# A change to a kernel

A Trainium2 kernel in raw Bass. Each change is traced through the code before it is run; then its result is given, and at the end why.

## The inputs

The reference program's inputs, by name, type and shape:

~~~text
L0_attn_x: float32 [2, 2048, 256]
L0_attn_Wq: float32 [256, 256]
L0_attn_bq: float32 [256]
L0_attn_Wk: float32 [256, 256]
L0_attn_bk: float32 [256]
L0_attn_Wv: float32 [256, 256]
L0_attn_bv: float32 [256]
L0_attn_Wo: float32 [256, 256]
L0_attn_bo: float32 [256]
L0_ffn_gamma_x: float32 [256]
L0_ffn_gamma_slot: float32 [256]
L0_ffn_slot_embeds: float32 [8, 128, 256]
L0_ffn_w1: float32 [256, 1024]
L0_ffn_w2: float32 [1024, 256]
L0_c: float32 [2, 256]
L0_wmod: float32 [256, 1536]
L1_attn_ln_gamma: float32 [256]
L1_attn_ln_beta: float32 [256]
L1_attn_W_in: float32 [256, 1160]
L1_attn_b_in: float32 [1160]
L1_attn_A_log: float32 [8]
L1_attn_D_skip: float32 [8]
L1_attn_dt_bias: float32 [8]
L1_attn_W_out: float32 [512, 256]
L1_attn_b_out: float32 [256]
L1_ffn_gate_w: float32 [16, 256]
L1_ffn_Wg: float32 [16, 512, 256]
L1_ffn_Wu: float32 [16, 512, 256]
L1_ffn_Wd: float32 [16, 256, 512]
L1_ffn_Ws_g: float32 [512, 256]
L1_ffn_Ws_u: float32 [512, 256]
L1_ffn_Ws_d: float32 [256, 512]
L1_c: float32 [2, 256]
L1_wmod: float32 [256, 1536]
~~~

## The kernel

This version passes the check below. Parts that the changes do not touch are left out, as marked.

~~~python
import concourse.bass as bass
from concourse import mybir
from contextlib import ExitStack
F32 = mybir.dt.float32
BF16 = mybir.dt.bfloat16
I32 = mybir.dt.int32
ALU = mybir.AluOpType
FR = mybir.dt.float32r
ACT = mybir.ActivationFunctionType
AX = mybir.AxisListType.X
P = 128
B, T, C = 2, 2048, 256
CH = C // P
NTB = T // P
NT = B * NTB
GT = 4
GW = GT * P
NG = NTB // GT
NMOD = 6
SA, CA, GA, SB, CB, GB = range(NMOD)
# ... lines 21 to 23 left out
E, SL = 8, 128
NS = E * SL
CREDIT = 1
USED = []
def setup(nc, ctx):
    def sb(name, shape, dt=F32):
        return ctx.enter_context(nc.sbuf_tensor(name, shape, dt))
# ... lines 31 to 40 left out
def over(row, n):
    return row.unsqueeze(1).to_broadcast([row.shape[0], n, row.shape[-1]])
# ... lines 43 to 71 left out
def attention(nc, m, w):
    scale = float(C) ** -0.5
    with ExitStack() as ctx:
        sb, ps, sem = setup(nc, ctx)
# ... lines 76 to 87 left out
        RING = 3
# ... lines 89 to 91 left out
        gamma, junk, ss = sb("b_gamma", [P, C]), sb("b_junk", [P, C], BF16), sb("b_ss", [P, E])
# ... lines 93 to 104 left out
        rows = [vals0[0:B, GT + k, :] for k in range(GT)] + [vals1[0:B, GT + k, :] for k in range(2)]
# ... lines 106 to 112 left out
        pS = ps("b_pS", [P, T])
# ... lines 114 to 124 left out
        ROWS = [(b, it) for b in range(B) for it in reversed(range(NTB))]
# ... lines 126 to 131 left out
        GROUPS = [(b, g) for b in range(B) for g in reversed(range(NG))]
# ... lines 133 to 158 left out
        at = {j: i for i, j in enumerate(jobs)}
# ... lines 160 to 163 left out
        def tile(p):
            b, g = GROUPS[p]
            return b * NTB + g * GT
# ... lines 167 to 175 left out
        def mod(i, which):
# ... lines 177 to 208 left out
        def _(pool):
# ... lines 210 to 219 left out
            def power(p):
                group = slice(tile(p), tile(p) + GT)
# ... lines 222 to 232 left out
            for p in range(NGR):
                group = slice(tile(p), tile(p) + GT)
# ... lines 235 to 254 left out
        def _(pe):
# ... lines 256 to 259 left out
            def modulation(job):
                l, b, c = MODS[job[1]]
                dst = free(job)
# ... lines 263 to 270 left out
            def key_in_query(job):
                dst = free(job)
# ... lines 273 to 294 left out
            def turn(job):
                _, p, o = job
                dst = free(job)
# ... lines 298 to 303 left out
            def query(job):
                _, p, o = job
                dst, cols = free(job), slice(slot(p) * GW, (slot(p) + 1) * GW)
# ... lines 307 to 311 left out
            def value(job):
                _, p, o = job
                dst, b = free(job), GROUPS[p][0]
# ... lines 315 to 321 left out
            def scores(n):
# ... lines 323 to 332 left out
                for g in range(blocks[n]):
                    w = width(n, g)
                    dst = pS[:, bank[n] + g * GW:bank[n] + g * GW + w]
# ... lines 336 to 344 left out
            def transposes(job):
                _, n, g = job
                dst = free(job)
# ... lines 348 to 351 left out
            def weighted(job):
# ... lines 353 to 356 left out
                r, total = prob[job] % RING, nkeys[ROWS[n][1]]
# ... lines 358 to 378 left out
        def _(act):
# ... lines 380 to 417 left out
            def exps(n):
# ... lines 419 to 423 left out
                nc.scalar.activation(pr[:, n % 2, 0:w], pS[:, bank[n]:bank[n] + w], ACT.Exp, bias=nmax[:, n % 2:n % 2 + 1], scale=scale,
                                     accum_out=esum[:, n % 2:n % 2 + 1]).then_inc(s["exp_done"], 1)
# ... lines 426 to 463 left out
        def _(dve):
# ... lines 465 to 482 left out
            def key_part(p):
                dst = along[:, tile(p):tile(p) + GT]
# ... lines 485 to 547 left out
            def stats(p):
                group = slice(tile(p), tile(p) + GT)
# ... lines 550 to 633 left out
def soft_mixture(nc, m, w):
    with ExitStack() as ctx:
        sb, ps, sem = setup(nc, ctx)
        gx, sl, junk = m.mod[:, 1, GA, :], m.mod[:, 0, GA, :], m.mod[:, 0, GA, :]
# ... lines 638 to 658 left out
        hid = work[:].rearrange("p s n -> p (s n)").rearrange("p (t n) -> p t n", n=512)
# ... lines 660 to 699 left out
        at = {k: n for n, k in enumerate(seq)}
# ... lines 701 to 779 left out
        def _(dve):
# ... lines 781 to 800 left out
            def rows(b, g):
# ... lines 802 to 1004 left out
        def _(act):
# ... lines 1006 to 1015 left out
            def exps(b, et):
# ... lines 1017 to 1020 left out
                nc.scalar.activation(work[:, et % 2], pL[:], ACT.Exp, bias=nmax[:, et % 2:et % 2 + 1],
                                     accum_out=esum[:, et % 2:et % 2 + 1]).then_inc(s["exp_done"], 1)
# ... lines 1023 to 1273 left out
def decays(nc, m, w):
    with ExitStack() as ctx:
        sb, ps, sem = setup(nc, ctx)
# ... lines 1277 to 1328 left out
        def _(dve):
# ... lines 1330 to 1370 left out
            nc.vector.tensor_tensor(b2[:], b2[:], bh[:].bitcast(F32), ALU.subtract).then_inc(s["b1"], 1)
            dve.wait_ge(s["b1"], 1)
            nc.vector.tensor_scalar(bh[:], bh[:].bitcast(F32), m.ident[:, 0:1], None, ALU.mult).then_inc(s["b2"], 1)
# ... lines 1374 to 1398 left out
EX = 16
FE = 512
FT = FE // P
CAP = T * 2 // EX
ROW = C + EX
RX = B * EX
BITS = 30
RADIX = 16
HB = 4
def state_space(nc, m, w):
    with ExitStack() as ctx:
        sb, ps, sem = setup(nc, ctx)
# ... lines 1411 to 1417 left out
        by_tile = spare[:, 0, 0:2 * P].rearrange("p (u k) -> p u k", u=2)
# ... lines 1419 to 1425 left out
        pz, px, pbc, pbt, py, pi, pst, pyT = [ps("g_p" + n, [P, 512]) for n in ("z", "x", "bc", "bt", "y", "i", "st", "yT")]
        po = pyT[:, 0:C]
# ... lines 1428 to 1430 left out
        mn, sm, ex = sb("h_mn", [P, 2, 1]), sb("h_sm", [P, 2, 1]), sb("h_ex", [P, 2, EX])
        pT, pg, pS = pi[:, 0:CH * P], py[:, 0:EX], pst[:, 0:P]
# ... lines 1433 to 1443 left out
        NJ = NTB * B
# ... lines 1445 to 1448 left out
        def _(sp):
# ... lines 1450 to 1461 left out
            def rows(r):
                sp.wait_ge(s["sc_done"], r + 1)
                sp.dma_start(m.rows.rearrange("(t p) c -> p t c", p=P)[:, tile(r), :], hx[:, r % HB]).then_inc(rows_out[r % HB], 16)
# ... lines 1465 to 1467 left out
            for dst, src in ((m.wg, w["Ws_gT"]), (m.wu, w["Ws_uT"]), (m.wd, w["Ws_dT"])):
                sp.dma_start(dst[:], src.rearrange("(h p) n -> p h n", p=P)).then_inc(s["shared_in"], 16)
# ... lines 1470 to 1475 left out
            for q in range(HB):
                sp.wait_ge(rows_out[q], 16 * NJ // HB)
        @block.gpsimd
        def _(pool):
            def products(n):
                b = n % B
                pool.wait_ge(s["xs_copied"], n + 1)
                pool.wait_ge(cs_in[b], (n // B + 1) * 48)
                pool.wait_ge(s["y_ready"], max(n - 1, 0))
                nc.gpsimd.tensor_tensor(heads(dtx[:, b]), heads(xs[:, b]), wide(cs[:, b, 0]), ALU.mult).then_inc(s["dtx_done"], 1)
                pool.wait_ge(s["st_ready"], max(n - 1, 0))
                nc.gpsimd.tensor_tensor(heads(xw[:, b]), heads(xs[:, b]), wide(cs[:, b, 1]), ALU.mult).then_inc(s["xw_done"], 1)
                pool.wait_ge(s["t2_done"], max(n - 1, 0))
                nc.gpsimd.tensor_tensor(heads(xD[:, b]), heads(xs[:, b]), wide(dskip[:]), ALU.mult).then_inc(s["xD_done"], 1)
# ... lines 1490 to 1506 left out
        def _(act):
            def high(n):
                if n >= 2:
                    act.wait_ge(s["ip_ready"], n - 1)
                nc.scalar.copy(uh[:, n % B], m.uT[:, :, tile(n) * P:(tile(n) + 1) * P]).then_inc(s["uh_done"], 1)
# ... lines 1512 to 1520 left out
            def y_high(n):
                act.wait_ge(s["yT_ready"], n + 1)
                act.wait_ge(s["o_ready"], n)
# ... lines 1524 to 1537 left out
            def copy_turned(r):
                act.wait_ge(s["hT_ready"], r + 1)
                nc.scalar.copy(m.hT[:, :, tile(r) * P:(tile(r) + 1) * P],
                               pT.rearrange("p (k t) -> p k t", k=CH)).then_inc(s["hT_copied"], 1)
            def weights(r):
                act.wait_ge(s["mn_done"], r + 1)
                act.wait_ge(s["sc_done"], max(r - 1, 0))
                act.wait_ge(s["bt2_done"], max(r - 1, 0))
                nc.scalar.activation(ex[:, r % 2], pg, ACT.Exp, bias=mn[:, r % 2], scale=-1.0,
                                     accum_out=sm[:, r % 2]).then_inc(s["ex_done"], 1)
# ... lines 1548 to 1554 stand in the diff
            decay(0)
            act.wait_ge(s["zeroed"], 1)
            evacuate(0)
            by_state(0)
# ... lines 1559 to 1578 left out
        def _(dve):
            nc.vector.memset(bc, 0.0).then_inc(s["zeroed"], 1)
            nc.vector.memset(H[:], 0.0)
            nc.vector.memset(by_tile, 0.0)
            def low(n):
# ... lines 1584 to 1586 left out
                nc.vector.tensor_tensor(ul[:, n % B], m.uT[:, :, tile(n) * P:(tile(n) + 1) * P], uh[:, n % B].bitcast(F32),
                                        ALU.subtract).then_inc(s["ul_done"], 1)
# ... lines 1589 to 1595 left out
            def weigh(n):
# ... lines 1597 to 1599 left out
                nc.vector.tensor_tensor(mt, le[:, n % B], over(gm[:, n % B], HEADS), ALU.mult).then_inc(s["m_done"], 1)
# ... lines 1601 to 1606 left out
            def y_low(n):
                dve.wait_ge(s["yh_done"], n + 1)
                nc.vector.tensor_tensor(yl[:].rearrange("p k t -> p (k t)"), pyT[:],
                                        yh[:].rearrange("p k t -> p (k t)").bitcast(F32), ALU.subtract).then_inc(s["yl_done"], 1)
# ... lines 1611 to 1615 left out
            def sums(n):
                b = n % B
                dve.wait_ge(s["y_ready"], n + 1)
                dve.wait_ge(s["xD_done"], n + 1)
                nc.vector.tensor_tensor(xD[:, b], py[:], xD[:, b], ALU.add).then_inc(s["t2_done"], 1)
                dve.wait_ge(s["t2_done"], n + 1)
                nc.vector.tensor_tensor(y[:, b], y[:, b], xD[:, b], ALU.add).then_inc(s["y_done"], 1)
            def finish(n):
                xt = m.x[:, tile(n), :]
                dve.wait_ge(s["o_ready"], n + 1)
                nc.vector.tensor_tensor(xt, xt, po, ALU.add).then_inc(s["x_done"], 1)
# ... lines 1627 to 1634 left out
            def normalise(r):
# ... lines 1636 to 1638 left out
                nc.vector.scalar_tensor_tensor(out=row, in0=m.x[:, tile(r), :], scalar=mv[:, r % 2, 0:1], in1=m.mod[:, r % B, CB, :],
                                               op0=ALU.subtract, op1=ALU.mult).then_inc(s["scaled"], 1)
                dve.wait_ge(s["scaled"], r + 1)
                dve.wait_ge(s["powed"], r + 1)
                nc.vector.scalar_tensor_tensor(out=row, in0=row, scalar=rs[:, r % 2], in1=m.mod[:, r % B, SB, :],
                                               op0=ALU.mult, op1=ALU.add).then_inc(s["normed"], 1)
            def least_logit(r):
                dve.wait_ge(s["lg_ready"], r + 1)
                dve.wait_ge(s["ex_done"], max(r - 1, 0))
                nc.vector.tensor_reduce(mn[:, r % 2], pg, AX, ALU.min).then_inc(s["mn_done"], 1)
            def shares(r):
                dve.wait_ge(s["ex_done"], r + 1)
                nc.vector.reciprocal(sm[:, r % 2], sm[:, r % 2]).then_inc(s["rc_done"], 1)
                dve.wait_ge(s["rc_done"], r + 1)
# ... lines 1653 to 1659 stand in the diff
            masked(0)
            for n in range(LAST):
                if is_job(n - 2):
                    variance(n - 2)
# ... lines 1664 to 1683 left out
                if is_job(n):
                    sums(n)
# ... lines 1686 to 1690 left out
        def _(pe):
# ... lines 1692 to 1720 left out
            def states(n):
# ... lines 1722 to 1729 left out
                pe.wait_ge(s["s_copied"], max((n - 5) // B, 0))
# ... lines 1731 to 1741 left out
            def outputs(n):
# ... lines 1743 to 1747 left out
                last.then_inc(s["o_ready"], 1)
            def turn_rows(r):
                pe.wait_ge(s["normed"], r + 1)
                pe.wait_ge(s["hT_copied"], r)
                pe.wait_ge(s["t1_done"], min(r + 4, NJ))
# ... lines 1753 to 1755 left out
            def logits(r):
# ... lines 1757 to 1760 left out
                pe.wait_ge(s["t2_done"], min(r + 4, NJ))
                for k in range(CH):
                    last = nc.tensor.matmul(pg, m.hT[:, k, tile(r) * P:(tile(r) + 1) * P], minus_gw[:, k, :],
                                            start=k == 0, stop=k == CH - 1)
                last.then_inc(s["lg_ready"], 1)
            def by_expert(u):
                pe.wait_ge(s["bt2_done"], (u + 1) * B)
                pe.wait_ge(s["s_copied"], u)
                pe.wait_ge(s["h_done"], min(B * u + 7, NJ))
                nc.tensor.transpose(pS, by_tile[:, u % 2, :], m.ident[:]).then_inc(s["s_ready"], 1)
# ... lines 1771 to 1794 left out
                    by_expert((n - 6) // B)
def shared_and_choice(nc, m, w, out):
    with ExitStack() as ctx:
# ... lines 1798 to 1814 stand in the diff
        dmask = sb("j_dmask", [P, 8])
        mk = sb("j_mk", [P, NQ, 8, 2 * RADIX])
        red = sb("j_red", [P, NQ, 2 * RADIX])
        ix = sb("j_ix", [P, NQ, RADIX])
        rows = sb("j_rows", [2 * RX, P])
        pg, pu, po = ps("i_pg", [P, 2, GW]), ps("i_pu", [P, 2, GW]), ps("i_po", [P, GT, C])
# ... lines 1821 to 1858 stand in the diff
            g.iota(io[:], pattern=[[1, RADIX]], base=0, channel_multiplier=0, allow_small_or_imprecise_dtypes=True).then_inc(s["io"], 1)
            g.iota(lid[:], pattern=[[0, 1]], base=0, channel_multiplier=1, allow_small_or_imprecise_dtypes=True).then_inc(s["io"], 1)
            g.memset(dmask[:], 1.0).then_inc(s["dm"], 1)
            pool.wait_ge(s["dm"], 1)
            g.affine_select(out=dmask[:], in_=dmask[:], compare_op=ALU.is_ge, fill=0.0, base=0,
                            pattern=[[-RADIX, 8]], channel_multiplier=1).then_inc(s["dm"], 1)
# ... lines 1865 to 1920 stand in the diff
                pe.wait_ge(s["A0"], CHUNKS)
                for q in range(NQ):
                    for t in range(NTB):
                        last = nc.tensor.matmul(pI[:, q], A[:, t, q * 8:(q + 1) * 8, :].rearrange("p e a -> p (e a)"),
# ... lines 1925 to 1975 stand in the diff
                dve.wait_ge(s["w_done"], 1)
                v.tensor_scalar(upper[:], pl[:], 4, None, ALU.arith_shift_right).then_inc(s["ul"], 1)
                v.tensor_scalar(lower[:], pl[:], RADIX - 1, None, ALU.bitwise_and).then_inc(s["ul"], 1)
            def upper_table(c):
                dve.wait_ge(s["ul"], 2)
                dve.wait_ge(s["io"], 2)
                v.tensor_tensor(merged(part(A, c)), digit(upper, c),
                                io[:].unsqueeze(1).to_broadcast([P, NP // CHUNKS, RADIX]), ALU.is_equal).then_inc(s["A0"], 1)
            def lower_table(c):
                dve.wait_ge(s["ul"], 2)
# ... lines 1986 to 1995 stand in the diff
                for q in range(NQ):
                    v.tensor_tensor(mk[:, q], pI[:, q].rearrange("p (e k) -> p e k", e=8),
                                    dmask[:].unsqueeze(2).to_broadcast([P, 8, 2 * RADIX]), ALU.mult).then_inc(s["mk"], 1)
                dve.wait_ge(s["mk"], NQ)
                v.tensor_reduce(red[:], mk[:].rearrange("p q e k -> p q k e"), AX, ALU.add).then_inc(s["red"], 1)
# ... lines 2001 to 2045 stand in the diff
        NTOK = B * CAP // P
        xe, score = sb("k_xe", [P, 2, NTOK, ROW]), sb("k_score", [P, 2, NTOK, EX])
        xh, xl = sb("k_xh", [P, 2, CH, GW], FR), sb("k_xl", [P, 2, CH, GW], FR)
# ... lines 2049 to 2051 left out
        act_g = sb("k_act_g", [P, 2, GW])
        hid = sb("k_hid", [P, 2, GW])
        hh, hl = sb("k_hh", [P, 2, FT, GW], FR), sb("k_hl", [P, 2, FT, GW], FR)
        eo = sb("k_eo", [P, 2, NTOK, C])
        pg, pu, po, pT = ps("k_pg", [P, 2, GW]), ps("k_pu", [P, 2, GW]), ps("k_po", [P, NTOK, C]), ps("k_pT", [P, CH, GW])
        names = "t_ready xh_done xl_done wh_done wl_done gu_ready gelu_done hid_done hh_done hl_done o_ready eo_done score_kept".split()
# ... lines 2058 to 2060 left out
        def column(e, t):
            b, half = divmod(t, 2)
            return m.idx[:, (b * EX + e) * 2 + half:(b * EX + e) * 2 + half + 1]
        def steps(eng, step, ahead=1):
# ... lines 2065 to 2067 left out
            with eng.Fori(ahead, EX // 2 - 1) as i:
                step(i, 0)
                step(i, 1)
            step(EX // 2 - 1, 0)
            step(EX // 2 - 1, 1, True)
        def early(i):
            return isinstance(i, int) and i == 0
        @block.sync
        def _(sp):
            def load(i, k):
                e = i * 2 + k
                for j, name in enumerate(("WgT", "WuT", "WdT")):
                    src = w[name][bass.ds(e, 1)].squeeze(0).rearrange("(h p) n -> p h n", p=P)
# ... lines 2081 to 2088 left out
        def _(pool):
            def gather(e):
# ... lines 2091 to 2093 left out
                for t in range(NTOK):
                    nc.gpsimd.indirect_dma_start(out=xe[:, e % 2, t, :], out_offset=None, in_=m.rows,
                                                 in_offset=bass.IndirectOffsetOnAxis(ap=column(e, t), axis=0)).then_inc(gathered[e % 2], 16)
# ... lines 2097 to 2108 left out
            for k in range(2):
                pool.wait_ge(added[k], 16 * NTOK * EX // 2)
        @block.scalar
        def _(act):
# ... lines 2113 to 2115 left out
            def weights_high(i, k, j):
                if j == 0:
                    act.wait_ge(w_in[k], 48 * (i + 1))
                if j == 2 and not early(i):
                    act.wait_ge(s["o_ready"], i * 2 + k - 1)
                nc.scalar.copy(wh[:, k, j], wf[:, k, j]).then_inc(s["wh_done"], 1)
            def hidden_high(i, k, f):
                e = i * 2 + k
                act.wait_ge(s["hid_done"], e * FT + f + 1)
                if f == 0 and not early(i):
                    act.wait_ge(s["o_ready"], e - 1)
                nc.scalar.copy(hh[:, k, f], hid[:, f % 2]).then_inc(s["hh_done"], 1)
            def step(i, k, last=False):
                for f in range(FT):
                    n = (i * 2 + k) * FT + f
                    act.wait_ge(s["gu_ready"], n + 1)
                    if not (early(i) and k == 0 and f < 2):
                        act.wait_ge(s["hid_done"], n - 1)
                    nc.scalar.activation(act_g[:, f % 2], pg[:, f % 2], ACT.Gelu).then_inc(s["gelu_done"], 1)
# ... lines 2135 to 2146 left out
        def _(dve):
            def rows_low(i, k):
                dve.wait_ge(s["xh_done"], i * 2 + k + 1)
                nc.vector.tensor_tensor(xl[:, k], pT[:], xh[:, k].bitcast(F32), ALU.subtract).then_inc(s["xl_done"], 1)
# ... lines 2151 to 2153 left out
            def weights_low(i, k, j):
                dve.wait_ge(s["wh_done"], (i * 2 + k) * 3 + j + 1)
                nc.vector.tensor_tensor(wl[:, k, j], wf[:, k, j], wh[:, k, j].bitcast(F32), ALU.subtract).then_inc(s["wl_done"], 1)
            def hidden_low(i, k, f):
                dve.wait_ge(s["hh_done"], (i * 2 + k) * FT + f + 1)
                nc.vector.tensor_tensor(hl[:, k, f], hid[:, f % 2], hh[:, k, f].bitcast(F32), ALU.subtract).then_inc(s["hl_done"], 1)
            def output(i, k):
                e = i * 2 + k
                dve.wait_ge(s["score_kept"], e + 1)
                dve.wait_ge(s["o_ready"], e + 1)
# ... lines 2164 to 2169 left out
            def step(i, k, last=False):
                for f in range(FT):
                    n = (i * 2 + k) * FT + f
                    dve.wait_ge(s["gelu_done"], n + 1)
                    if not (early(i) and k == 0 and f < 2):
                        dve.wait_ge(s["hl_done"], n - 1)
                    nc.vector.tensor_tensor(hid[:, f % 2], act_g[:, f % 2], pu[:, f % 2], ALU.mult).then_inc(s["hid_done"], 1)
# ... lines 2177 to 2191 left out
        def _(pe):
            def rows(i, k):
# ... lines 2194 to 2201 left out
            def down(i, k):
                e = i * 2 + k
                pe.wait_ge(s["hl_done"], (e + 1) * FT)
                if not (early(i) and k == 0):
                    pe.wait_ge(s["eo_done"], e)
                for t in range(NTOK):
                    for f in range(FT):
                        tok, feat = slice(t * P, (t + 1) * P), slice(f * C, (f + 1) * C)
                        last = exact_matmul(nc, po[:, t], hh[:, k, f, tok], hl[:, k, f, tok], wh[:, k, 2, feat], wl[:, k, 2, feat],
                                            f == 0, f == FT - 1)
                last.then_inc(s["o_ready"], 1)
            def step(i, k, last_one=False):
# ... lines 2214 to 2216 left out
                for f in range(FT):
                    n = e * FT + f
                    if not (early(i) and k == 0 and f < 2):
                        pe.wait_ge(s["hid_done"], n - 1)
# ... lines 2221 to 2225 left out
                    last.then_inc(s["gu_ready"], 1)
                    if f == 0 and not (early(i) and k == 0):
                        down(i - 1 + k, 1 - k)
                    if f == 1 and not last_one:
                        rows(i + k, 1 - k)
            rows(0, 0)
            steps(pe, step)
            down(EX // 2 - 1, 1)
def program(nc, a, out):
# ... lines 2235 to 2237 left out
    m.uT_dram = nc.dram_tensor("uT_dram", [P, CH, B * T], F32).ap()
    m.x_dram = nc.dram_tensor("x_dram", [P, NTB, C], F32).ap()
    with ExitStack() as ctx:
        sb, ps, sem = setup(nc, ctx)
        m.x = sb("x", [P, NT, C])
        m.x_at = nc.sbuf_base - NT * C * 4
        m.mod = sb("mod", [P, B, NMOD, C])
        m.dt = m.mod[:, 0, SB, :].rearrange("p (t h) -> p t h", h=HEADS)
        m.ident, m.mask = sb("ident", [P, P]), sb("mask", [P, 2 * P], BF16)
        m.neghalf, m.st = sb("neghalf", [P, NT]), sb("st", [P, NT, 6])
        m.mean, m.rstd, m.tmp = sb("mean", [P, NT]), sb("rstd", [P, NT]), sb("tmp", [P, NT])
        m.idx = sb("idx", [P, 2 * RX], I32)
# ... lines 2250 to 2258 left out
                m.qb, m.vrow, m.kq = sb("qb", [P, CH]), sb("vrow", [P, B, C]), sb("kq", [P, 1])
                m.identb = sb("identb", [P, P], BF16)
                attention(nc, m, a)
            soft_mixture(nc, m, a)
# ... lines 2263 to 2269 stand in the diff
            with ExitStack() as inner:
                sb, _, _ = setup(nc, inner)
                m.cum_dram = nc.dram_tensor("cum_dram", [NT * HEADS, P], F32).ap()
# ... lines 2273 to 2276 left out
                m.wout = m.wd
# ... lines 2278 to 2288 left out
def kernel(**inputs):
# ... lines 2290 to 2293 left out
    cols = lambda v: np.ascontiguousarray(v.reshape(-1, P).T)
    arrays = {
        "x": g["L0_attn_x"].reshape(B * T, C),
        "c_cols": np.stack([np.ascontiguousarray(g[f"L{l}_c"].T.reshape(CH, P, B).transpose(1, 0, 2)) for l in range(2)]),
        "wmod0": g["L0_wmod"], "wmod1": g["L1_wmod"],
        "Wq": g["L0_attn_Wq"], "Wk": g["L0_attn_Wk"], "Wv": g["L0_attn_Wv"], "WoT": g["L0_attn_Wo"].T,
# ... lines 2300 to 2321 left out
~~~

## The check

Each version is built for the chip and then run in the instruction-level simulator with its race detector on. The run must end, and the outputs must be finite and agree with the reference within bounds. A version can fail by a data race, a semaphore race, a deadlock, NaN or inf, wrong values, a read of memory that it has not written, or a refusal by the build. The simulator fills memory that was never written with NaN and refuses most reads of bytes that still belong to an earlier tile. The race detector takes semaphore waits and drains, with what follows from them, as order. Queue order serves between TensorE's matmuls and transposes, except in the row-tile case below; on another engine it does not order a compute instruction's write after an earlier compute instruction's read, whatever the distance. It also counts as data races, when nothing orders them, two engines on one PSUM bank and 32-partition quadrant, reads included; two matmuls from different row tiles of one tiling mode into one bank and quadrant; and two Pool instructions in which different Q7 cores both read or both write the same 16 partitions, the cores being counted from each operand's start partition. A wait on an engine's compute instruction covers its earlier compute instructions. Most reads of SBUF or PSUM bytes last written under another tensor's name are refused, padding included.

## Change 1, to the kernel above

~~~diff
--- before.py
+++ after.py
@@ -1548,7 +1548,8 @@
             def scores(r):
                 act.wait_ge(s["rc_done"], r + 1)
                 act.wait_ge(s["s_ready"], max(r // B - 1, 0))
-                nc.scalar.activation(by_tile[:, r // B % 2, r % B * EX:(r % B + 1) * EX], ex[:, r % 2], ACT.Copy,
+                at = r // B // GT * RX + r % B * EX
+                nc.scalar.activation(by_tile[:, r // B % 2, at:at + EX], ex[:, r % 2], ACT.Copy,
                                      scale=sm[:, r % 2]).then_inc(s["bt2_done"], 1)
             high(0)
             high(1)
@@ -1653,7 +1654,8 @@
                 nc.vector.tensor_scalar(hx[:, r % HB, C:ROW], ex[:, r % 2], sm[:, r % 2], None, ALU.mult).then_inc(s["sc_done"], 1)
             def keep_scores(u):
                 dve.wait_ge(s["s_ready"], u + 1)
-                nc.vector.tensor_copy(m.sc[:, u * P:(u + 1) * P], pS[0:RX, :]).then_inc(s["s_copied"], 1)
+                quarter = slice(u // GT * RX, (u // GT + 1) * RX)
+                nc.vector.tensor_copy(m.sc[quarter, u % GT * P:(u % GT + 1) * P], pS[quarter, :]).then_inc(s["s_copied"], 1)
             low(0)
             low(1)
             gates(0)
@@ -1798,17 +1800,16 @@
         sb, ps, sem = setup(nc, ctx)
         act_g = sb("i_act_g", [P, 2, GW])
         hid = sb("i_hid", [P, B, FT, GW])
+        wd = sb("i_wd", [P, B, FT, C])
         ob = sb("i_ob", [P, B, GT, C])
-        prefix, cand, add = [sb("i_" + n, [RX, 1], I32) for n in ("prefix", "cand", "add")]
-        bits = sb("i_bits", [RX, BITS], I32)
-        cnt, room = sb("i_cnt", [RX, 1]), sb("i_room", [RX, 1])
-        junk = sb("i_junk", [RX, T])
-        place = junk[:]
+        same, below = sb("i_same", [P, GT, RX]), sb("i_below", [P, GT, RX])
+        prefix, cand, add = [sb("i_" + n, [P, 1], I32) for n in ("prefix", "cand", "add")]
+        bits = sb("i_bits", [P, BITS], I32)
+        cnt, above, equal, room, offset = [sb("i_" + n, [P, 1]) for n in ("cnt", "above", "equal", "room", "offset")]
+        taken, tied, rank = [sb("i_" + n, [P, GW]) for n in ("taken", "tied", "rank")]
         NP, NQ = NTB * RX, 4
         A = sb("j_A", [P, NTB, RX, RADIX], BF16)
         R = sb("j_R", [P, NTB, RX, 2, RADIX], BF16)
-        flat = A[0:RX].rearrange("p t e a -> p (t e a)").bitcast(F32)
-        eq, rank = flat[:, 0:T], flat[:, T:2 * T]
         pl = sb("j_pl", [P, NP], I32)
         upper, lower = sb("j_upper", [P, NP], I32), sb("j_lower", [P, NP], I32)
         io, lid = sb("j_io", [P, RADIX]), sb("j_lid", [P, 1])
@@ -1821,38 +1822,50 @@
         pI = ps("j_pI", [P, NQ, 8 * 2 * RADIX])
         pW = pI[:, 0:2].rearrange("p q n -> p (q n)")
         pX = pI[:, 0, 0:2 * RX]
-        names = ("gu_ready gelu_done hid_done o_ready ga_done ob_done bit0 bits cand cnt add prefix c0 c1 c2 c3 c4 c5 c6 placed "
+        ptotal, pabove, ptied, poffset = [pI[:, 0, k:k + 1] for k in range(4)]
+        names = ("gu_ready gelu_done hid_done o_ready ob_done gain bit0 bits cand cnt total add prefix "
+                 "groups same below0 below1 below2 below above equal sums ranked room0 room picked taken placed0 offset moved placed "
                  "io w_ready w_done ul A0 B0 R0 R1 i_ready mk red ix rows_in x_ready dm").split()
         s = {n: sem("i_" + n) for n in names}
         stored = [sem(f"i_stored{b}") for b in range(B)]
         block = ctx.enter_context(nc.Block())
         NJ = NG * B
-        SEARCHED = 5
-        PER = BITS // SEARCHED
         CHUNKS = 4
         part = lambda t, c: t[:, c * NTB // CHUNKS:(c + 1) * NTB // CHUNKS]
         merged = lambda t: t.rearrange("p t e a -> p (t e) a")
         digit = lambda t, c: t[:, c * NP // CHUNKS:(c + 1) * NP // CHUNKS].unsqueeze(2).to_broadcast([P, NP // CHUNKS, RADIX])
-        def groups(eng, group):
-            with eng.Fori(0, SEARCHED // B) as i:
-                for b in range(B):
-                    group(i * B + b, i, b)
-            for g in range(SEARCHED // B * B, NJ):
-                group(g, g // B, g % B)
+        tile = lambda n: n % GT * GT + n // GT
+        flat = lambda t: t.rearrange("p q r -> p (q r)")
+        SUMS, OFFSET, TURN, PRODUCTS, LISTED = BITS + 1, BITS + 4, BITS + 5, 55, 71
+        def pieces(up, down):
+            k = 0
+            for g in range(NJ):
+                for f in range(FT):
+                    for half in range(2):
+                        up(g, f, half, k)
+                        k += 1
+                    if f == 0 and g:
+                        for quarter in range(GT):
+                            down(g - 1, quarter, k)
+                            k += 1
+            for quarter in range(GT):
+                down(NJ - 1, quarter, k)
+                k += 1
         @block.sync
         def _(sp):
-            for owed in [s[n] for n in "o_ready hid_done ga_done prefix".split()] + stored:
-                sp.sem_inc(owed, CREDIT)
-            def group(g, i, b):
+            def store(g):
                 sp.wait_ge(s["ob_done"], g + 1)
-                sp.dma_start(out.rearrange("(t p) c -> p t c", p=P)[:, bass.ds(b * NTB + i * GT, GT), :],
-                             ob[:, b]).then_inc(stored[b], 16)
-            groups(sp, group)
+                sp.dma_start(out.rearrange("(t p) c -> p t c", p=P)[:, g % B * NTB + g // B * GT:g % B * NTB + (g // B + 1) * GT, :],
+                             ob[:, g % B]).then_inc(stored[g % B], 16)
+            for g in range(5):
+                store(g)
             sp.wait_ge(s["ix"], 1)
             for q in range(NQ):
                 sp.dma_start(rows[q * 16:(q + 1) * 16, :].rearrange("r (a b) -> r a b", a=8), ix[:, q, :]).then_inc(s["rows_in"], 16)
+            for g in range(5, NJ):
+                store(g)
             for b in range(B):
-                sp.wait_ge(stored[b], 16 * NG + CREDIT)
+                sp.wait_ge(stored[b], 16 * NG)
         @block.gpsimd
         def _(pool):
             g = nc.gpsimd
@@ -1865,56 +1878,44 @@
             pool.wait_ge(s["dm"], 2)
             g.affine_select(out=dmask[:], in_=dmask[:], compare_op=ALU.is_ge, fill=0.0, base=RADIX - 1,
                             pattern=[[RADIX, 8]], channel_multiplier=-1).then_inc(s["dm"], 1)
-            def group(n, i, b):
-                pool.wait_ge(s["ga_done"], n + 1 + CREDIT)
-                g.tensor_tensor(ob[:, b], ob[:, b], m.x[:, bass.ds(b * NTB + i * GT, GT), :], ALU.add).then_inc(s["ob_done"], 1)
-            groups(pool, group)
         @block.scalar
         def _(act):
-            def group(g, i, b):
-                for f in range(FT):
-                    n = g * FT + f
-                    act.wait_ge(s["gu_ready"], n + 1)
-                    act.wait_ge(s["hid_done"], n - 1 + CREDIT) if (f >= 2) else act.wait_ge(s["hid_done"], g * FT + CREDIT)
-                    nc.scalar.activation(act_g[:, f % 2], pg[:, f % 2], ACT.Gelu).then_inc(s["gelu_done"], 1)
-                    if isinstance(g, int) and g == NJ - 1:
-                        places(f)
             def places(c):
                 act.wait_ge(s["R0"], (c + 1) * NTB // CHUNKS * B)
                 one = merged(part(R, c)[:, :, :, 1, :])
                 nc.scalar.activation(one, one, ACT.Copy, scale=lid[:]).then_inc(s["R1"], 1)
             act.wait_ge(s["io"], 2)
-            groups(act, group)
+            for n in range(NJ * FT):
+                act.wait_ge(s["gu_ready"], n + 1)
+                act.wait_ge(s["hid_done"], max(n - 1, 0))
+                nc.scalar.activation(act_g[:, n % 2], pg[:, n % 2], ACT.Gelu).then_inc(s["gelu_done"], 1)
+                if n == 3 * FT + 2:
+                    places(0)
+                if n == 4 * FT:
+                    places(1)
+                if n == 4 * FT + 1:
+                    places(2)
+                if n == 4 * FT + 2:
+                    places(3)
         @block.tensor
         def _(pe):
-            def group(g, i, b):
-                at = g if isinstance(g, int) else None
-                for f in range(FT):
-                    n = g * FT + f
-                    if f >= 2:
-                        pe.wait_ge(s["hid_done"], n - 1 + CREDIT)
-                    else:
-                        pe.wait_ge(s["hid_done"], g * FT + CREDIT)
-                    for dst, wt in ((pg, m.wg), (pu, m.wu)):
-                        for k in range(CH):
-                            last = nc.tensor.matmul(dst[:, f % 2], wt[:, k, f * P:(f + 1) * P],
-                                                    m.hT[:, k, bass.ds(b * T + i * GW, GW)], start=k == 0, stop=k == CH - 1)
-                    last.then_inc(s["gu_ready"], 1)
-                    if at == NJ - 2 and f == 0:
-                        by_token()
-                    if at == NJ - 1 and f == FT - 1:
-                        products()
-                pe.wait_ge(s["hid_done"], (g + 1) * FT + CREDIT)
-                pe.wait_ge(s["ga_done"], g + CREDIT)
-                for t in range(GT):
-                    for f in range(FT):
-                        last = nc.tensor.matmul(po[:, t], hid[:, b, f, t * P:(t + 1) * P], m.wd[:, f, :],
-                                                start=f == 0, stop=f == FT - 1)
-                last.then_inc(s["o_ready"], 1)
+            def total(j):
+                if j == 0:
+                    pe.wait_ge(s["same"], 1)
+                pe.wait_ge(s["cnt"], j + 1)
+                nc.tensor.matmul(ptotal, flat(same), cnt[:], start=True, stop=True).then_inc(s["total"], 1)
+            def sums():
+                pe.wait_ge(s["equal"], 1)
+                pe.wait_ge(s["below"], 1)
+                nc.tensor.matmul(pabove, flat(same), above[:], start=True, stop=True)
+                nc.tensor.matmul(ptied, flat(below), equal[:], start=True, stop=True).then_inc(s["sums"], 1)
+            def place_offset():
+                pe.wait_ge(s["placed0"], 1)
+                nc.tensor.matmul(poffset, flat(below), rank[:, GW - 1:GW], start=True, stop=True).then_inc(s["offset"], 1)
             def by_token():
                 pe.wait_ge(s["placed"], 1)
-                for t in range(NTB):
-                    last = nc.tensor.transpose(pW[:, t * RX:(t + 1) * RX], place[:, t * P:(t + 1) * P], m.ident[0:RX, 0:RX])
+                for k in range(GT):
+                    last = nc.tensor.transpose(pW[:, k * P:(k + 1) * P], tied[:, k * P:(k + 1) * P], m.ident[:])
                 last.then_inc(s["w_ready"], 1)
             def products():
                 pe.wait_ge(s["R1"], CHUNKS)
@@ -1925,51 +1926,97 @@
                                                 R[:, t, q * 8:(q + 1) * 8].rearrange("p e k b -> p (e k b)"),
                                                 start=t == 0, stop=t == NTB - 1)
                 last.then_inc(s["i_ready"], 1)
-            groups(pe, group)
-            pe.wait_ge(s["rows_in"], 16 * NQ)
-            nc.tensor.transpose(pX, rows[:], m.ident[0:2 * RX, 0:2 * RX]).then_inc(s["x_ready"], 1)
+            def small(k):
+                if k < BITS:
+                    total(k)
+                if k == SUMS:
+                    sums()
+                if k == OFFSET:
+                    place_offset()
+                if k == TURN:
+                    by_token()
+                if k == PRODUCTS:
+                    products()
+                if k == LISTED:
+                    pe.wait_ge(s["rows_in"], 16 * NQ)
+                    nc.tensor.transpose(pX, rows[:], m.ident[0:2 * RX, 0:2 * RX]).then_inc(s["x_ready"], 1)
+            def up(g, f, half, k):
+                n = g * FT + f
+                tok = slice(g % B * T + g // B * GW, g % B * T + (g // B + 1) * GW)
+                dst, wt = ((pg, m.wg), (pu, m.wu))[half]
+                if half == 0:
+                    pe.wait_ge(s["hid_done"], max(n - 1, 0))
+                for c in range(CH):
+                    last = nc.tensor.matmul(dst[:, f % 2], wt[:, c, f * P:(f + 1) * P], m.hT[:, c, tok], start=c == 0, stop=c == CH - 1)
+                if half:
+                    last.then_inc(s["gu_ready"], 1)
+                small(k)
+            def down(g, t, k):
+                if t == 0:
+                    pe.wait_ge(s["hid_done"], (g + 1) * FT)
+                    pe.wait_ge(s["ob_done"], g)
+                    pe.wait_ge(s["gain"], B)
+                for f in range(FT):
+                    last = nc.tensor.matmul(po[:, t], hid[:, g % B, f, t * P:(t + 1) * P], wd[:, g % B, f, :],
+                                            start=f == 0, stop=f == FT - 1)
+                if t == GT - 1:
+                    last.then_inc(s["o_ready"], 1)
+                small(k)
+            pieces(up, down)
         @block.vector
         def _(dve):
             v = nc.vector
             prefix_f, cand_f = prefix[:].bitcast(F32), cand[:].bitcast(F32)
+            identq = m.ident[:].rearrange("p (q r) -> p q r", r=RX)
             v.memset(prefix[:], 0)
+            v.memset(below[:, 0, :], 0.0)
             v.memset(bits[:, 0:1], 1 << (BITS - 1)).then_inc(s["bit0"], 1)
             dve.wait_ge(s["bit0"], 1)
+            v.tensor_copy(cand[:], bits[:, 0:1]).then_inc(s["cand"], 1)
             for k in range(1, BITS):
                 last = v.tensor_scalar(bits[:, k:k + 1], bits[:, 0:1], k, None, ALU.logical_shift_right)
             last.then_inc(s["bits"], 1)
-            dve.wait_ge(s["bits"], 1)
-            def search(j):
-                bit = bits[:, bass.ds(j, 1)]
-                dve.wait_ge(s["prefix"], j + CREDIT)
-                v.tensor_tensor(cand[:], prefix[:], bit, ALU.bitwise_or).then_inc(s["cand"], 1)
+            v.tensor_reduce(same[:, 0, :], identq.rearrange("p q r -> p r q"), AX, ALU.add).then_inc(s["groups"], 1)
+            dve.wait_ge(s["groups"], 1)
+            v.tensor_copy(same[:, 1:GT, :], same[:, 0:1, :].to_broadcast([P, GT - 1, RX])).then_inc(s["same"], 1)
+            def count(j):
                 dve.wait_ge(s["cand"], j + 1)
-                v.tensor_scalar(junk[:], m.sc[:], cand_f, 0.0, ALU.is_ge, ALU.add, accum_out=cnt[:]).then_inc(s["cnt"], 1)
-                dve.wait_ge(s["cnt"], j + 1)
-                v.scalar_tensor_tensor(out=add[:], in0=cnt[:], scalar=float(CAP), in1=bit, op0=ALU.is_ge, op1=ALU.mult).then_inc(s["add"], 1)
+                v.tensor_scalar(taken[:], m.sc[:], cand_f, 0.0, ALU.is_ge, ALU.add, accum_out=cnt[:]).then_inc(s["cnt"], 1)
+            def decide(j):
+                bit = bits[:, j:j + 1]
+                dve.wait_ge(s["total"], j + 1)
+                dve.wait_ge(s["bits"], 1)
+                v.scalar_tensor_tensor(out=add[:], in0=ptotal, scalar=float(CAP), in1=bit, op0=ALU.is_ge, op1=ALU.mult).then_inc(s["add"], 1)
                 dve.wait_ge(s["add"], j + 1)
                 v.tensor_tensor(prefix[:], prefix[:], add[:], ALU.bitwise_or).then_inc(s["prefix"], 1)
-            def choose(f):
-                if f == 0:
-                    dve.wait_ge(s["prefix"], BITS + CREDIT)
-                    v.tensor_scalar(junk[:], m.sc[:], prefix_f, 0.0, ALU.is_gt, ALU.add, accum_out=cnt[:]).then_inc(s["c0"], 1)
-                    v.tensor_scalar(eq, m.sc[:], prefix_f, None, ALU.is_equal).then_inc(s["c1"], 1)
-                if f == 1:
-                    dve.wait_ge(s["c1"], 1)
-                    v.tensor_tensor_scan(rank, eq, eq, 0.0, ALU.add, ALU.bypass).then_inc(s["c2"], 1)
-                    dve.wait_ge(s["c0"], 1)
-                    v.tensor_scalar(room[:], cnt[:], -1.0, float(CAP), ALU.mult, ALU.add).then_inc(s["c3"], 1)
-                if f == 2:
-                    dve.wait_ge(s["c2"], 1)
-                    dve.wait_ge(s["c3"], 1)
-                    v.scalar_tensor_tensor(out=eq, in0=rank, scalar=room[:], in1=eq, op0=ALU.is_le, op1=ALU.mult).then_inc(s["c4"], 1)
-                    dve.wait_ge(s["c4"], 1)
-                    v.tensor_tensor(eq, eq, junk[:], ALU.add).then_inc(s["c5"], 1)
-                if f == 3:
-                    dve.wait_ge(s["c5"], 1)
-                    v.tensor_tensor_scan(rank, eq, eq, 0.0, ALU.add, ALU.bypass).then_inc(s["c6"], 1)
-                    dve.wait_ge(s["c6"], 1)
-                    v.tensor_tensor(place, rank, eq, ALU.mult).then_inc(s["placed"], 1)
+                dve.wait_ge(s["prefix"], j + 1)
+                if j + 1 < BITS:
+                    v.tensor_tensor(cand[:], prefix[:], bits[:, j + 1:j + 2], ALU.bitwise_or).then_inc(s["cand"], 1)
+                    count(j + 1)
+            def compare():
+                v.tensor_scalar(taken[:], m.sc[:], prefix_f, 0.0, ALU.is_gt, ALU.add, accum_out=above[:]).then_inc(s["above"], 1)
+                v.tensor_scalar(tied[:], m.sc[:], prefix_f, 0.0, ALU.is_equal, ALU.add, accum_out=equal[:]).then_inc(s["equal"], 1)
+                dve.wait_ge(s["equal"], 1)
+                v.tensor_tensor_scan(rank[:], tied[:], tied[:], 0.0, ALU.add, ALU.bypass).then_inc(s["ranked"], 1)
+            def pick():
+                dve.wait_ge(s["sums"], 1)
+                v.tensor_scalar(room[:], pabove, -1.0, float(CAP), ALU.mult, ALU.add).then_inc(s["room0"], 1)
+                dve.wait_ge(s["room0"], 1)
+                v.tensor_tensor(room[:], room[:], ptied, ALU.subtract).then_inc(s["room"], 1)
+                dve.wait_ge(s["ranked"], 1)
+                dve.wait_ge(s["room"], 1)
+                v.scalar_tensor_tensor(out=tied[:], in0=rank[:], scalar=room[:], in1=tied[:], op0=ALU.is_le, op1=ALU.mult).then_inc(s["picked"], 1)
+                dve.wait_ge(s["picked"], 1)
+                dve.wait_ge(s["above"], 1)
+                v.tensor_tensor(tied[:], tied[:], taken[:], ALU.add).then_inc(s["taken"], 1)
+                dve.wait_ge(s["taken"], 1)
+                v.tensor_tensor_scan(rank[:], tied[:], tied[:], 0.0, ALU.add, ALU.bypass).then_inc(s["placed0"], 1)
+            def place():
+                dve.wait_ge(s["offset"], 1)
+                v.tensor_copy(offset[:], poffset).then_inc(s["moved"], 1)
+                dve.wait_ge(s["moved"], 1)
+                dve.wait_ge(s["placed0"], 1)
+                v.scalar_tensor_tensor(out=tied[:], in0=rank[:], scalar=offset[:], in1=tied[:], op0=ALU.add, op1=ALU.mult).then_inc(s["placed"], 1)
             def digits():
                 dve.wait_ge(s["w_ready"], 1)
                 v.tensor_scalar(pl[:], pW, -1.0, None, ALU.add).then_inc(s["w_done"], 1)
@@ -1986,10 +2033,10 @@
                 v.tensor_tensor(merged(part(R, c)[:, :, :, 1, :]), digit(lower, c),
                                 io[:].unsqueeze(1).to_broadcast([P, NP // CHUNKS, RADIX]), ALU.is_equal).then_inc(s["B0"], 1)
                 dve.wait_ge(s["B0"], c + 1)
-                for t in range(c * NTB // CHUNKS, (c + 1) * NTB // CHUNKS):
+                for n in range(c * NTB // CHUNKS, (c + 1) * NTB // CHUNKS):
                     for b in range(B):
                         e = slice(b * EX, (b + 1) * EX)
-                        v.tensor_scalar(R[:, t, e, 0, :], R[:, t, e, 1, :], float(b * NTB + t), None, ALU.mult).then_inc(s["R0"], 1)
+                        v.tensor_scalar(R[:, n, e, 0, :], R[:, n, e, 1, :], float(b * NTB + tile(n)), None, ALU.mult).then_inc(s["R0"], 1)
             def lists():
                 dve.wait_ge(s["i_ready"], 1)
                 dve.wait_ge(s["dm"], 3)
@@ -2001,45 +2048,62 @@
                 dve.wait_ge(s["red"], 1)
                 v.scalar_tensor_tensor(out=ix[:], in0=red[:, :, 0:RADIX], scalar=float(P), in1=red[:, :, RADIX:],
                                        op0=ALU.mult, op1=ALU.add).then_inc(s["ix"], 1)
-            def group(g, i, b):
-                at = g if isinstance(g, int) else None
-                for f in range(FT):
-                    n = g * FT + f
+            def gain(b):
+                v.tensor_tensor(wd[:, b], m.wd[:], over(m.mod[:, b, GB, :], FT), ALU.mult).then_inc(s["gain"], 1)
+            def up(g, f, half, k):
+                n = g * FT + f
+                if k < BITS:
+                    decide(k)
+                if k == BITS - 1:
+                    dve.wait_ge(s["prefix"], BITS)
+                    compare()
+                if k == SUMS:
+                    pick()
+                if half:
                     dve.wait_ge(s["gelu_done"], n + 1)
-                    dve.wait_ge(s["o_ready"], g + CREDIT)
-                    v.tensor_tensor(hid[:, b, f], act_g[:, f % 2], pu[:, f % 2], ALU.mult).then_inc(s["hid_done"], 1)
-                    if at is None or at < SEARCHED:
-                        search(g * PER + f)
-                    elif at == SEARCHED:
-                        choose(f)
-                    elif at == NJ - 2 and f == 1:
-                        digits()
-                    elif at == NJ - 2 and f == 2:
-                        upper_table(0)
-                    elif at == NJ - 2 and f == 3:
-                        lower_table(0)
-                    elif at == NJ - 1 and f == 0:
-                        lower_table(2)
-                    elif at == NJ - 1 and f == 1:
-                        upper_table(3)
-                    elif at == NJ - 1 and f == 2:
-                        lower_table(3)
-                if at is None or at < SEARCHED:
-                    for j in range(FT, PER):
-                        search(g * PER + j)
-                if at == NJ - 2:
-                    upper_table(1)
-                    lower_table(1)
+                    dve.wait_ge(s["o_ready"], max(g - 1, 0))
+                    v.tensor_tensor(hid[:, g % B, f], act_g[:, f % 2], pu[:, f % 2], ALU.mult).then_inc(s["hid_done"], 1)
+                if k in (2, 4):
+                    gain(k // 2 - 1)
+                if k == 6:
+                    dve.wait_ge(s["groups"], 1)
+                    v.tensor_copy(below[:, 1, :], identq[:, 0, :]).then_inc(s["below0"], 1)
+                    dve.wait_ge(s["below0"], 1)
+                    v.tensor_tensor(below[:, 2, :], below[:, 1, :], identq[:, 1, :], ALU.add).then_inc(s["below1"], 1)
+                    dve.wait_ge(s["below1"], 1)
+                    v.tensor_tensor(below[:, 3, :], below[:, 2, :], identq[:, 2, :], ALU.add).then_inc(s["below"], 1)
+                if g == 3 and f and half:
+                    (lower_table, upper_table)[(f + 1) % 2](f // 2)
+                if g == 4 and f == 0 and half:
                     upper_table(2)
-                if at == NJ - 1:
+                if g == 4 and f == 1 and half:
+                    lower_table(3)
+                if k == PRODUCTS + 2:
                     lists()
-                dve.wait_ge(s["o_ready"], g + 1 + CREDIT)
-                if not (isinstance(i, int) and i == 0):
-                    dve.wait_ge(stored[b], 16 * i + CREDIT)
-                v.tensor_tensor(ob[:, b], po[:], over(m.mod[:, b, GB, :], GT), ALU.mult).then_inc(s["ga_done"], 1)
-            groups(dve, group)
-            dve.wait_ge(s["x_ready"], 1)
-            v.tensor_copy(m.idx[:], pX)
+                if k == LISTED:
+                    dve.wait_ge(s["x_ready"], 1)
+                    v.tensor_copy(m.idx[:], pX)
+            def down(g, t, k):
+                if k < BITS:
+                    decide(k)
+                if k == OFFSET:
+                    place()
+                if k == TURN:
+                    digits()
+                if k == TURN + 1:
+                    upper_table(0)
+                if g == 3 and t == 0:
+                    lower_table(2)
+                if g == 3 and t == 2:
+                    upper_table(3)
+                if t == GT - 1:
+                    dve.wait_ge(s["o_ready"], g + 1)
+                    if g >= B:
+                        dve.wait_ge(stored[g % B], 16 * (g // B))
+                    v.tensor_tensor(ob[:, g % B], po[:], m.x[:, g % B * NTB + g // B * GT:g % B * NTB + (g // B + 1) * GT, :],
+                                    ALU.add).then_inc(s["ob_done"], 1)
+            count(0)
+            pieces(up, down)
 def experts(nc, m, w, out):
     with ExitStack() as ctx:
         sb, ps, sem = setup(nc, ctx)
@@ -2263,7 +2327,7 @@
         recycle(nc)
         with ExitStack() as scope:
             sb, _, _ = setup(nc, scope)
-            m.uT, m.sc = sb("uT", [P, CH, B * T]), sb("sc", [RX, T])
+            m.uT, m.sc = sb("uT", [P, CH, B * T]), sb("sc", [P, GW])
             m.hT = m.uT
             m.wg, m.wu, m.wd = sb("ws_g", [P, CH, FE]), sb("ws_u", [P, CH, FE]), sb("ws_d", [P, FT, C])
             m.rows = nc.dram_tensor("rows_dram", [B * T, ROW], F32).ap()
~~~

### Trace

1. The diff, hunk by hunk.
- `scores(r)`: the column in `by_tile` becomes `at = r // B // GT * RX + r % B * EX`.
- `keep_scores(u)`: copies quarter `u // GT` of `pS` into `m.sc`, now [128, 512].
- Allocations: `junk`, `place`, `eq` go; `wd`, `same`, `below`, `taken`, `tied`, `rank` and small columns come.
- Names: `ptotal`..`poffset` are columns 0 to 3 of `pI[:, 0]`; the credits go; `pieces` numbers the work with `k`.
- SP, Pool, Act, PE: unrolled; Pool's addition is removed; `total`, `sums`, `place_offset`, `by_token`, `products` and the `rows` transpose are placed by `small(k)`.
- DVE: the search is split into `count`/`decide`; `pick`, `place`, the tables, `lists` and the copy to `m.idx` are placed in `up` or `down` by `k`.
- `program`: `m.sc` shape.

2. Constants: B=2, NTB=16, NG=4, NJ=8, FT=4, GT=4, RX=32, BITS=30. `pieces`: g=0 uses k 0..7, all `up`. Every later group up to 7 takes 12: two `up` (f=0), four `down(g-1)`, six `up`. So g=1 is 8..19 with down at 10..13, g=2 is 20..31 with down 22..25, g=3 is 32..43 with down 34..37, g=4 is 44..55 with down 46..49, g=5 is 56..67 with down 58..61, g=6 is 68..79 with down 70..73, g=7 is 80..91 with down 82..85; then 92..95 is `down(7)`.

3. Scores. u=0: columns 0..31, partitions 0..31 of `pS`, `m.sc[0:32, 0:128]`. u=7: `at` 32 or 48, `m.sc[32:64, 384:512]`. u=15: partitions 96..127, columns 384..511. All of `m.sc` is written. Stale columns of `by_tile` from an earlier quarter land on `pS` rows that are not copied. The copy still follows `s_ready` and gives `s_copied`. Closed.

4. Is the search ordered? `count(0)` gives cnt 1; PE after piece 0 waits `cnt` 1 and gives `total` 1; DVE `decide(0)` waits `total` 1, reads `ptotal`, then `add`, `prefix`, `cand` 2, and `count(1)`. The PE write j+1 waits `cnt` j+2, which DVE reaches only after `add` j+1, so bank 0 of `pI` is never touched by both engines at once. `cnt` is overwritten only after `total`, so the PE read is over. `prefix` and `below[:, 0]` were set before the `bit0` increment, and the wait on `bit0` covers earlier instructions.

5. Can PE and DVE block each other? At piece k PE runs its matmuls, then `total(k)`, whose `cnt` came from `decide(k-1)`. DVE at piece k first decides. PE's `hid_done` n-1 asks for `hid` n-2, from an earlier piece. `down(0)` at k=10 waits `hid_done` 4 (k=7) and `gain` 2 (k=2, 4). DVE at k=13 waits `o_ready` 1, given before `total(13)`. No cycle.

6. Each timed step, checked against the function that handles it on DVE.
- BITS-1 = 29: g=2, f=2, `up`; `compare` is in `up`. Matches.
- SUMS = 31: `up(2,3,1)`; `pick` is in `up`. Matches.
- OFFSET = 34 and TURN = 35: `down(2,0)` and `down(2,1)`; `place` and `digits` are in `down`. `upper_table(0)` at 36 is also `down`.
- `lists` at PRODUCTS+2 = 57: `up(5,0,1)`. Matches.
- LISTED = 71: 71 - 68 = 3, thus `down(5,1)`. On DVE, `if k == LISTED:` with `v.tensor_copy(m.idx[:], pX)` stands inside `up`; `down` tests only BITS, OFFSET, TURN, TURN+1 and g/t conditions.

7. Is the copy really lost? The `up` calls of g=6 have k 68, 69 and 74..79; none is 71, and k is global and grows by one per piece. The old tail `v.tensor_copy(m.idx[:], pX)` after `groups(dve, group)` is removed, and after `pieces(up, down)` nothing follows. PE calls `small(k)` from both functions, so the transpose runs and `x_ready` rises, but no one reads it. No deadlock follows: nothing waits on the missing copy.

8. Who reads `m.idx`? `column(e, t)` returns a column of it, and `gather` passes it to `indirect_dma_start` as `IndirectOffsetOnAxis(ap=column(e, t), axis=0)`. `m.idx` is `sb("idx", [P, 2 * RX], I32)` of its own in `program`; the only printed writer was the removed copy. Lines that might initialise it are left out, but none shown does. The gather therefore takes row numbers from bytes never written; as fill pattern, they would also point outside `rows_dram`'s 4096 rows.

9. The remaining places. Tables: the eight are issued at k=36, 39, 41, 43, 45, 46, 48, 51, once each. `places(0)` waits `R0` 8, met by `lower_table(0)` at n=13, before gelu 14's follower; `places(3)` waits 32, met at k=51. `products` at 55 waits `R1` 4 and `A0` 4, all available.

10. `sums` and `place_offset` write bank 0 with start set. The Trainium skill's PSUM page says the start flag clears the bits and not the data, so `pabove` survives `ptied`'s matmul. DVE reads `pabove` and `ptied` before `placed0`, and `poffset` before `placed`, so the next PE write follows each. `by_token` fills 4 × 128 = 512 columns, one bank. Slot n = 4k+q holds true tile 4q+k, which `tile(n)` gives.

11. `ob`: DVE at g≥2 waits `stored[g % B]` 16·(g//B); SP's final wait is 64 per half. `ix` is made at k=57, before `ob_done` 5 at k=61, so SP's order store 0..4, `ix`, store 5.. does not block PE at 71. PSUM is 2+2+2+2 banks. The 8 KiB `junk` leaves and `m.sc` shrinks, against 8 KiB of `wd` and some 7 KiB of others; the total cannot be formed.

12. Weighing: the search, scores and ordering hold, and no earlier fault was found. The lost copy is certain on every schedule, since `k == 71` only occurs in `down`. The run is expected to pass through `shared_and_choice` and to be refused at the first gather in `experts`, reading `m.idx` that was never written (or indexing outside the rows). Wrong values would need `m.idx` to be filled by an unseen line.

Verdict before the run: it reads memory that it has not written, or goes out of bounds (chance of passing: 3 in 100).

### Result

The version read memory that it had not written, or went out of bounds.

~~~text
RuntimeError: Attempt to read data for sbuf tensor idx (id: 15) accessed memory that's uninitialized
~~~

## Trying a fix

Steps 6 to 8 found this fault. The tensor `idx` of the message is `m.idx`, first read through `column(e, t)` by the gather. A repair must issue its copy where piece 71 falls, in the DVE `down`, beside PE's transpose.

~~~diff
--- before.py
+++ after.py
@@ -2081,10 +2081,10 @@
                 if k == PRODUCTS + 2:
                     lists()
+            def down(g, t, k):
+                if k < BITS:
+                    decide(k)
                 if k == LISTED:
                     dve.wait_ge(s["x_ready"], 1)
                     v.tensor_copy(m.idx[:], pX)
-            def down(g, t, k):
-                if k < BITS:
-                    decide(k)
                 if k == OFFSET:
                     place()
~~~

The copy now runs once, in `down(5, 1)`. Its wait on `x_ready` needs `rows_in` 64, hence `ix` from piece 57 and SP's stores 0 to 4, whose last `ob_done` comes at piece 61, so no cycle arises. Bank 0 of `pI` has no later writer. No space or semaphore count changes. The remaining risk is that real row numbers expose a wrong place or tile order, or a race that the stop hid; the recount finds neither. Chance of passing: 88 in 100.

The patched version passed the check.

The run confirms that `m.idx` is filled before the gather and that no hidden fault followed; the patched version was not run on a chip. The patch cures the fault and gives up no overlap or part of the change. "A repair must issue its copy where piece 71 falls" is too strong: a copy after `pieces(up, down)` would also follow the transpose. That the gather reads first is likely, since left-out lines stand between.

## Why change 1 failed

The rule that decides it comes from the code: an action guarded by k exists only if that k falls in the function holding the guard. Before the change the copy stood unconditionally after `groups(dve, group)`, so no count could lose it. On a chip (not run) the gather would take leftover bytes as row numbers, so a run would be harmed: the printed code shows no other writer.

The trace in hindsight. Step 6 decided it, by finding the kind of piece that `LISTED` lands on; step 7 confirmed it, and both hold. Step 8 rested on left-out lines for the absence of an initialiser, and said so; the message settles that doubt. Its remark that the rows could be out of range is untested, since the read itself was refused. Step 11 left the space total unformed; the run reaching a read shows that the build took it. The pass of the patched version bears out step 12, which found the search, scores and ordering sound.

To carry over. When work is scheduled by a running piece number shared by several kinds of piece, work out which kind each constant lands on, and check that, on each engine with a part in the action, the handler for that kind holds that part, or that the part is issued elsewhere in a valid order, above all when an unconditional tail copy was removed for it.
